# A change to a kernel

A Trainium2 kernel in raw Bass. Each change is traced through the code before it is run; then its result is given, and at the end why.

## The inputs

From the reference program:

~~~python
kernel_name = 'mk_sandwich_d1_jaxref_r8_d59c61'
~~~

The reference program's inputs, by name, type and shape:

~~~text
L0_attn_inputs: float32 [2, 1024, 128]
L0_attn_ln1_g: float32 [128]
L0_attn_ln1_b: float32 [128]
L0_attn_Wq: float32 [128, 16, 8]
L0_attn_Wk: float32 [128, 16, 8]
L0_attn_Wv: float32 [128, 16, 8]
L0_attn_Whq: float32 [16, 8, 32]
L0_attn_Whk: float32 [16, 8, 32]
L0_attn_Wo: float32 [16, 8, 128]
L0_attn_ln2_g: float32 [128]
L0_attn_ln2_b: float32 [128]
L0_attn_W1: float32 [128, 512]
L0_attn_b1: float32 [512]
L0_attn_W2: float32 [512, 128]
L0_attn_b2: float32 [128]
L0_ffn_ln1_w: float32 [4, 128]
L0_ffn_ln2_w: float32 [4, 128]
L0_ffn_wq: float32 [4, 128, 1024]
L0_ffn_wk: float32 [4, 128, 256]
L0_ffn_wv: float32 [4, 128, 256]
L0_ffn_wo: float32 [4, 1024, 128]
L0_ffn_wr: float32 [4, 128, 8]
L0_ffn_wg: float32 [4, 8, 128, 256]
L0_ffn_wu: float32 [4, 8, 128, 256]
L0_ffn_wd: float32 [4, 8, 256, 128]
~~~

## The kernel

This version passes the check below. Parts that the changes do not touch are left out, as marked.

~~~python
from contextlib import ExitStack
import numpy as np
import concourse.bass as bass
from concourse import mybir
F32 = mybir.dt.float32
F32R = mybir.dt.float32r
BF16 = mybir.dt.bfloat16
ALU = mybir.AluOpType
ACT = mybir.ActivationFunctionType
AX = mybir.AxisListType
P = 128
B, SEQ, D = 2, 1024, 128
TPB = SEQ // P
NT = B * TPB
# ... lines 15 to 18 left out
CLUSTER = 0.1
L, NH, NKV, HD, FF, E = 4, 16, 4, 64, 256, 8
GQ = NH // NKV
CG = GQ * HD + 2 * HD
# ... lines 23 to 28 stand in the diff
    def __init__(self, sem, name, kind, eps, src, out, turned=None):
        self.square = None
        self.kind, self.eps, self.src, self.out, self.turned = kind, eps, src, out, turned
        self.vec, self.act, self.ten = sem(name + "_vec"), sem(name + "_act"), sem(name + "_ten")
# ... lines 33 to 35 left out
        self.steps_vec = self.out_ready + (0 if turned is None else (8 if turned == "split" else 4))
# ... lines 37 to 40 left out
def program(nc, x_in, ln1_g, ln1_b, Wq, Wk, Wv, Whq, Whk, Wo, ln2_g, ln2_b, W1, b1, W2, b2,
            f_ln1, f_ln2, wq, wk, wv, wo, wr, wg, wu, wd, cos_in, sin_in, out, debug=None):
    with ExitStack() as ctx:
        def sem(name):
            return ctx.enter_context(nc.semaphore(name))
        def sb(name, shape, dt=F32, where=ctx):
            return where.enter_context(nc.sbuf_tensor(name, shape, dt))
# ... lines 48 to 53 stand in the diff
        tot = sb("tot", [P, NT])
        mean = sb("mean", [P, NT])
        vsum = sb("vsum", [P, NT])
        veps = sb("veps", [P, NT])
        std = sb("std", [P, NT])
        rstd = sb("rstd", [P, NT])
        ident = sb("ident", [P, P])
        identb = sb("identb", [P, P], BF16)
        blk = sb("blk", [TPB, TPB, P])
# ... lines 63 to 69 left out
        n0 = Norm(sem, "n0", "ln", 1e-5, outer, inner)
        n1 = Norm(sem, "n1", "ln", 1e-6, inner, normed, "whole")
        n2 = Norm(sem, "n2", "ln", 1e-6, inner, normed, "whole")
        n3 = Norm(sem, "n3", "ln", 1e-5, inner, normed)
        n4 = Norm(sem, "n4", "ln", 1e-5, outer, inner)
        n5 = Norm(sem, "n5", "rms", 1e-5, inner, normed, "split")
        n6 = Norm(sem, "n6", "rms", 1e-5, inner, normed, "split")
        n7 = Norm(sem, "n7", "ln", 1e-5, inner, normed)
# ... lines 78 to 106 left out
        second = ExitStack()
        xh = sb("xh", [P, NT * P], F32R, where=second)
        xl = sb("xl", [P, NT * P], F32R, where=second)
        wst = sb("wst", [P, NKV, CG], where=second)
        wah = sb("wah", [P, NKV, CG], F32R, where=second)
        wal = sb("wal", [P, NKV, CG], F32R, where=second)
        wos = sb("wos", [P, NKV, 2, D], where=second)
        cosT = sb("cosT", [P, TPB, HD], where=second)
        sinT = sb("sinT", [P, TPB, HD], where=second)
        maskq = sb("maskq", [P, P], BF16, where=second)
# ... lines 117 to 126 stand in the diff
        att = sb("att", [P, 2, 256], where=second)
        wrs = sb("wrs", [P, E], where=second)
        wrh = sb("wrh", [P, E], F32R, where=second)
        wrl = sb("wrl", [P, E], F32R, where=second)
        comb = sb("comb", [P, NT, E], where=second)
        order = sb("order", [P, E], where=second)
        est = sb("est", [P, WE], where=second)
        eh = [sb(f"eh{i}", [P, WE], F32R, where=second) for i in range(2)]
        el = [sb(f"el{i}", [P, WE], F32R, where=second) for i in range(2)]
        attn_only = ExitStack()
        rope_a = sb("rope_a", [P, 5, HD], where=attn_only)
# ... lines 138 to 145 stand in the diff
        square2 = sb("square2", [P, NT, D], where=expert_only)[:, :, :]
        rt = [sb(f"rt{i}", [P, NT, E], where=expert_only) for i in range(6)]
        r1 = [sb(f"r1_{i}", [P, NT], where=expert_only) for i in range(4)]
        gate = sb("gate", [P, 2, 512], where=expert_only)
# ... lines 150 to 153 left out
        second.close()
# ... lines 155 to 168 left out
        s_up1, s_re1, s_dn1, s_dx1 = sem("up1_in_psum"), sem("relu1"), sem("down1_in_psum"), sem("down1_added")
        s_r1, s_r2 = sem("outer1_updated"), sem("outer2_updated")
        s_cs2, s_cs1, s_c2l = sem("constants2_made"), sem("constants1_zeroed"), sem("constants2_loaded")
        s_aw, s_ew = sem("attention_weights_loaded"), sem("expert_weights_loaded")
# ... lines 173 to 179 stand in the diff
        s_cl1, s_cl2 = sem("clipped_after_attention"), sem("clipped_after_experts")
        s_rl, s_rv, s_re = sem("router_logits_in_psum"), sem("router_steps"), sem("router_exp")
        s_eh, s_el = sem("expert_weights_high"), sem("expert_weights_low")
        s_gu, s_si, s_hf, s_hh, s_hl = (sem("gate_up_in_psum"), sem("silu"), sem("hidden_full"),
# ... lines 184 to 189 stand in the diff
            for s, value in start:
                v.wait_ge(s, value)
            base, k = run * n.steps_vec, 0
            abase, tbase = run * n.steps_act, run * n.steps_ten
# ... lines 194 to 199 left out
            x = n.src
# ... lines 201 to 263 left out
        def _(sp):
# ... lines 265 to 289 left out
            with sp.Fori(0, L) as l:
                sp.wait_ge(s_cl1, l + 1)
                for g in range(NKV):
# ... lines 293 to 296 left out
                    for q in range(2):
                        for i in range(2):
                            r0 = q0 + (2 * q + i) * HD
                            sp.dma_start(wos[q * HD:(q + 1) * HD, g, i, :], wo[ds(l), r0:r0 + HD, :].rearrange("a f d -> (a f) d")).then_inc(s_aw, 16)
                sp.dma_start(wrs[:, :], wr[ds(l), :, :].rearrange("a d e -> (a d) e")).then_inc(s_aw, 16)
                with sp.Fori(0, E) as e:
                    sp.wait_ge(s_el, l * E + e + 1)
                    sp.dma_start(est[:, 0:FF], wg[ds(l), ds(e), :, :].rearrange("a e d n -> (a e d) n")).then_inc(s_ew, 16)
                    sp.dma_start(est[:, FF:2 * FF], wu[ds(l), ds(e), :, :].rearrange("a e d n -> (a e d) n")).then_inc(s_ew, 16)
                    for f in range(2):
                        sp.dma_start(est[:, 2 * FF + f * D:2 * FF + (f + 1) * D],
                                     wd[ds(l), ds(e), f * P:(f + 1) * P, :].rearrange("a e p d -> (a e p) d")).then_inc(s_ew, 16)
# ... lines 309 to 314 left out
        def _(g_):
            g = nc.gpsimd
            g_.sem_inc(s_su, 4)
            g.memset(bd[:, :, :], 0.0).then_inc(s_const, 1)
            g.memset(ident[:, :], 0.0).then_inc(s_cs1, 1)
            g.memset(blk[:, :, :], 0.0).then_inc(s_cs1, 1)
            g_.wait_ge(s_cs1, 2)
            g.affine_select(out=ident[:, :], in_=ident[:, :], compare_op=ALU.not_equal, fill=1.0, base=0,
                            pattern=[[-1, P]], channel_multiplier=1).then_inc(s_const, 1)
            g.affine_select(out=blk[:, :, :], in_=blk[:, :, :], compare_op=ALU.not_equal, fill=-1.0, base=0,
                            pattern=[[-1, TPB], [0, P]], channel_multiplier=1).then_inc(s_const, 1)
            g.memset(v32[:, :, :, :], 0.0).then_inc(s_v32c, 1)
            g_.wait_ge(s_v32c, 1)
# ... lines 328 to 331 left out
                return
            g_.wait_ge(s_r1, 1)
            g.memset(maskq[:, :], 0.0).then_inc(s_cs2, 1)
# ... lines 335 to 355 stand in the diff
                        it = (l * NKV + gg) * B + b
                        for t in range(1, TPB):
                            for kt in range(1, t + 1):
                                i = TRI[t] + kt
                                n = it * TRI[TPB] + i
                                g_.wait_ge(s_ex, n + 5)
                                if kt == 1:
                                    g_.wait_ge(s_dn, it * TPB + t + 1)
                                    before = prob[:, (i - 1) % 4, :]
                                else:
                                    g_.wait_ge(s_su, n + 4)
                                    before = psum_k[:, t % 2, :]
                                g.tensor_tensor(psum_k[:, t % 2, :], before, prob[:, i % 4, :],
                                                ALU.add).then_inc(s_su, 1 if kt > 1 else 2 + (t == 1))
                with g_.Fori(0, E // 2) as ep:
                    for ee in range(2):
                        le = (l * (E // 2) + ep) * 2 + ee
                        g_.wait_ge(s_eh, le + 1)
                        g.tensor_tensor(el[ee][:, :], est[:, :], eh[ee][:, :], ALU.subtract).then_inc(s_el, 1)
        @block.scalar
        def _(a):
            act = nc.scalar.activation
# ... lines 378 to 383 stand in the diff
            norm_scalar(a, n0)
            norm_scalar(a, n1)
            for T in range(NT):
                a.wait_ge(s_qkv, T + 1)
                act(qkv[:, T, :], psS[:, T % 4, 0:3 * P], ACT.Copy).then_inc(s_qkv_sb, 1)
            for u in range(2 * NT):
                dst = (qb, kb)[u // NT][:, u % NT, :]
                a.wait_ge(s_sma, 2 * u + 2)
                act(dst, dst, ACT.Exp).then_inc(s_sme, 1)
            a.wait_ge(s_tmc, 2)
            a.wait_ge(s_smb, 3 * 2 * NT)
            with a.Fori(0, NG1) as g:
                for b in range(B):
                    it = g * B + b
                    for t in range(TPB):
                        u, T = it * TPB + t, b * TPB + t
# ... lines 400 to 404 left out
                        act(tmq[:, :, 0:64].rearrange("p h (r n) -> p h r n", r=2),
                            qh.unsqueeze(2).broadcast_to([P, HG, 2, NB]), ACT.Copy, scale=CLUSTER).then_inc(s_tmh, 1)
                        act(tmq[:, :, 104:120].rearrange("p h (r n) -> p h r n", r=2),
                            qq.unsqueeze(2).broadcast_to([P, HG, 2, F1]), ACT.Copy, scale=float(F1) ** -0.5).then_inc(s_tmh, 1)
                        act(tmk[:, :, 0:32], kh, ACT.Copy).then_inc(s_tmh, 1)
                        act(tmk[:, :, 64:96], kh, ACT.Copy).then_inc(s_tmh, 1)
                        act(tmk[:, :, 104:112], kk, ACT.Copy).then_inc(s_tmh, 1)
                        act(tmk[:, :, 120:128], kk, ACT.Copy).then_inc(s_tmh, 1)
                        a.wait_ge(s_tt1, 2 * u + 2)
                        act(qst[:, :, t * P:(t + 1) * P], psM[:, 0, :].rearrange("p (h n) -> p h n", h=HG),
                            ACT.Copy).then_inc(s_st, 1)
                    for c in range(2):
                        for kt in range(TPB):
                            for pair in range(2):
# ... lines 419 to 421 left out
                                act(pr1[:, kt % 2, 2 * pair:2 * pair + 2, :], psS[:, 2 * pair:2 * pair + 2, :],
                                    ACT.Exp).then_inc(s_ex1, 1)
            norm_scalar(a, n2)
            for c in range(4):
                for m in range(MCH):
# ... lines 427 to 430 left out
                    act(relu1[:, c % 2, m, :], psS[:, n % 4, :], ACT.Relu, bias=b1c[:, m:m + 1]).then_inc(s_re1, 1)
# ... lines 432 to 434 left out
            norm_scalar(a, n4)
            with a.Fori(0, L) as l:
                a.wait_ge(s_aw, N_AW * l + N_AW)
# ... lines 438 to 466 stand in the diff
                with a.Fori(0, E // 2) as ep:
                    for ee in range(2):
                        le = (l * (E // 2) + ep) * 2 + ee
                        a.wait_ge(s_ew, 64 * le + 64)
                        a.wait_ge(s_yd, 4 * le + 4)
                        act(eh[ee][:, :], est[:, :], ACT.Copy).then_inc(s_eh, 1)
                        for c in range(4):
                            j = le * 4 + c
                            for f in range(2):
# ... lines 476 to 478 left out
                                act(gate[:, f, :], psS[:, f, :], ACT.Silu).then_inc(s_si, 1)
                            a.wait_ge(s_yd, j + 7)
                            for f in range(2):
                                a.wait_ge(s_hf, j * 2 + f + 3)
                                act(hidh[:, c % 2, f, :], hid[:, f, :], ACT.Copy).then_inc(s_hh, 1)
            norm_scalar(a, n7, 0)
        @block.tensor
        def _(t_):
            mm = nc.tensor.matmul
# ... lines 488 to 493 stand in the diff
            norm_tensor(t_, n1)
            t_.wait_ge(s_w1, N_W1)
            for T in range(NT):
                t_.wait_ge(n1.vec, n1.full(T // 4))
                if T >= 4:
                    t_.wait_ge(s_qkv_sb, T - 3)
                mm(psS[:, T % 4, 0:3 * P], xT[:, T * P:(T + 1) * P], w_qkv[:, :, :].rearrange("p a n -> p (a n)"),
                   start=True, stop=True).then_inc(s_qkv, 1)
            for side in range(2):
# ... lines 503 to 512 left out
                for T in range(NT):
                    u = side * NT + T
                    t_.wait_ge(s_turn_sb, side * 4 + T // 4 + 1)
                    if u >= 2:
                        t_.wait_ge(s_sma, 2 * (u - 2) + 2)
                    mm(psO[u % 2][:, :], turned[:, T * P:(T + 1) * P], bd[:, side, :], start=True, stop=True).then_inc(s_lg, 1)
            with t_.Fori(0, NG1) as g:
                for b in range(B):
# ... lines 521 to 535 left out
                    for h in range(HG):
                        for t in range(TPB):
                            m = (it * HG + h) * TPB + t
                            t_.wait_ge(s_mr1, m + 1)
                            for kc in range(2):
                                dst = psM[:, kc, :] if t % 2 == 0 else psS[:, kc, :]
# ... lines 542 to 579 left out
            for c in range(4):
                t_.wait_ge(s_on1, 4 * NG1 * B + 1)
# ... lines 582 to 586 left out
            for c in range(4):
                t_.wait_ge(s_a1s, c + 1)
                for i in range(4):
                    T = 4 * c + i
# ... lines 591 to 602 left out
            for c in range(4):
# ... lines 604 to 608 left out
                for i in range(4):
                    for m in range(MCH):
                        ins = mm(psO[c % 2][:, i * P:(i + 1) * P], relu1[:, c % 2, m, i * P:(i + 1) * P], w_dn[:, m, :],
                                 start=(m == 0), stop=(m == MCH - 1))
# ... lines 613 to 719 stand in the diff
                    ts = slice(T * P, (T + 1) * P)
                    o = psO[0][:, T * E:(T + 1) * E]
                    mm(o, xh[:, ts], wrh[:, :], start=True, stop=False)
                    mm(o, xh[:, ts], wrl[:, :], start=False, stop=False)
                    ins = mm(o, xl[:, ts], wrh[:, :], start=False, stop=True)
                ins.then_inc(s_rl, 1)
                with t_.Fori(0, E // 2) as ep:
                    for ee in range(2):
                        le = (l * (E // 2) + ep) * 2 + ee
# ... lines 729 to 759 left out
        def _(v):
            vec = nc.vector
            v.sem_inc(s_on1, 1)
            v.sem_inc(s_stv, 1)
# ... lines 764 to 770 stand in the diff
            v.sem_inc(s_hf, 2)
            v.sem_inc(s_hl, 2)
            v.sem_inc(s_yx, 2)
            v.sem_inc(s_el, 1)
# ... lines 775 to 777 left out
            norm_vector(v, n1, 0, gcol[:, 0:1], gcol[:, 1:2], start=((n0.vec, n0.steps_vec),))
            for n in range(8):
# ... lines 780 to 782 left out
                vec.tensor_copy(turned[:, (n % 4) * 512:(n % 4 + 1) * 512], psM[:, n % 2, :]).then_inc(s_turn_sb, 1)
# ... lines 784 to 789 left out
                def off(u):
                    dst = (qb, kb)[u // NT][:, u % NT, :].rearrange("p (h n) -> p h n", h=H1)
                    lg = psO[u % 2][:, :].rearrange("p (h n) -> p h n", h=H1)
                    v.wait_ge(s_lg, u + 1)
                    vec.tensor_reduce(smm[:, u % 2, :], lg, AX.X, ALU.max).then_inc(s_sma, 1)
                    v.wait_ge(s_sma, 2 * u + 1)
                    vec.tensor_tensor(dst, lg, smm[:, u % 2, :].unsqueeze(2).broadcast_to([P, H1, NB]), ALU.subtract).then_inc(s_sma, 1)
                off(softmax_from)
                for u in range(softmax_from, softmax_to):
                    if u + 1 < softmax_to:
                        off(u + 1)
                    dst = (qb, kb)[u // NT][:, u % NT, :].rearrange("p (h n) -> p h n", h=H1)
                    v.wait_ge(s_sme, u + 1)
                    vec.tensor_reduce(sms[:, u % 2, :], dst, AX.X, ALU.add).then_inc(s_smb, 1)
                    v.wait_ge(s_smb, 3 * u + 1)
                    vec.reciprocal(smr[:, u % 2, :], sms[:, u % 2, :]).then_inc(s_smb, 1)
# ... lines 806 to 810 left out
            with v.Fori(0, NG1) as g:
                for b in range(B):
# ... lines 813 to 816 left out
                    for t in range(TPB):
                        u, T = it * TPB + t, b * TPB + t
# ... lines 819 to 831 left out
                    for h in range(HG):
                        for t in range(TPB):
                            m = (it * HG + h) * TPB + t
                            v.wait_ge(s_mm1, m + 1)
                            src = psM[:, :, :] if t % 2 == 0 else psS[:, 0:2, :]
                            vec.tensor_reduce(mx1[:, h, t:t + 1], src, AX.XY, ALU.max).then_inc(s_mr1, 1)
                        v.wait_ge(s_mt1, it * HG + h + 1)
                        vec.tensor_tensor(qst[96:104, h, :].rearrange("p (t n) -> p t n", t=TPB),
                                          psO[h % 2][0:TPB, 0:P].unsqueeze(1).broadcast_to([TPB, TPB, P]),
                                          blk[0:TPB, :, :], ALU.mult).then_inc(s_mw1, 1)
                    for c in range(2):
                        o = it * 2 + c
                        v.wait_ge(s_pv1, o * TPB + TPB + 2)
                        vec.tensor_copy(osb[:, c, :], psO[c][:, :]).then_inc(s_oc1, 1)
                        v.wait_ge(s_ot1, o + 1)
                        tok = psM[:, c, :].rearrange("p (t h f) -> p t h f", t=4, h=HG)
                        vec.reciprocal(rd1[:, :, :], tok[:, :, :, F1]).then_inc(s_on1, 1)
                        v.wait_ge(s_on1, 2 * o + 2)
                        vec.tensor_tensor(attn1[:, b * TPB + 4 * c:b * TPB + 4 * c + 4, ds(g * (HG * F1), HG * F1)]
                                          .rearrange("p t (h f) -> p t h f", h=HG), tok[:, :, :, 0:F1],
                                          rd1[:, :, :].unsqueeze(3).broadcast_to([P, 4, HG, F1]), ALU.mult).then_inc(s_on1, 1)
            for c in range(4):
                v.wait_ge(s_a1t, c + 1)
                vec.tensor_copy(turned[:, c * 512:(c + 1) * 512], psM[:, c % 2, :]).then_inc(s_a1s, 1)
            for c in range(4):
                v.wait_ge(s_wo1, c + 1)
                r = inner[:, 4 * c:4 * c + 4, :].rearrange("p t d -> p (t d)")
                vec.tensor_tensor(r, r, psS[:, c, :], ALU.add).then_inc(s_wo1x, 1)
            norm_vector(v, n2, 0, gcol[:, 2:3], gcol[:, 3:4], start=((s_wo1x, 4),))
            for c in range(4):
                v.wait_ge(s_dn1, c + 1)
                r = inner[:, 4 * c:4 * c + 4, :].rearrange("p t d -> p (t d)")
                vec.tensor_tensor(r, r, psO[c % 2][:, :], ALU.add).then_inc(s_dx1, 1)
            v.wait_ge(s_dx1, 4)
            vec.tensor_tensor(inner[:, :, :], inner[:, :, :], b2r[:, :].unsqueeze(1).broadcast_to([P, NT, D]), ALU.add).then_inc(s_dx1, 1)
            norm_vector(v, n3, start=((s_dx1, 5),))
            v.wait_ge(n3.vec, n3.steps_vec)
            vec.tensor_tensor(outer[:, :, :], outer[:, :, :], normed[:, :, :], ALU.add).then_inc(s_r1, 1)
            if debug == 1:
# ... lines 871 to 925 stand in the diff
                k = 0
                def route(ins):
                    nonlocal k
# ... lines 929 to 932 left out
                def over(x):
                    return x[:, :].unsqueeze(2).broadcast_to([P, NT, E])
# ... lines 935 to 958 left out
                with v.Fori(0, E // 2) as ep:
                    for ee in range(2):
# ... lines 961 to 972 left out
                        def add(c):
# ... lines 974 to 977 left out
                            for i in range(4):
                                T = 4 * c + i
# ... lines 980 to 1002 left out
def kernel(**inputs):
# ... lines 1004 to 1008 left out
    for name, a in [(n, inputs[n]) for n in _INS] + [("rope_cos", cos), ("rope_sin", sin)]:
        a = np.ascontiguousarray(a)
        arrays[f"in_{name}"] = a
        args.append(nc.dram_tensor(f"in_{name}", a.shape, mybir.dt.from_np(a.dtype), kind="ExternalInput").ap())
    args.append(nc.dram_tensor("out_0", (B, SEQ, D), F32, kind="ExternalOutput").ap())
# ... lines 1014 to 1016 left out
~~~

## The check

Each version is built for the chip and then run in the instruction-level simulator with its race detector on. The run must end, and the outputs must be finite and agree with the reference within bounds. A version can fail by a data race, a semaphore race, a deadlock, NaN or inf, wrong values, a read of memory that it has not written, or a refusal by the build. The simulator fills memory that was never written with NaN and refuses most reads of bytes that still belong to an earlier tile. The race detector takes semaphore waits and drains, with what follows from them, as order. Queue order serves between TensorE's matmuls and transposes, except in the row-tile case below; on another engine it does not order a compute instruction's write after an earlier compute instruction's read, whatever the distance. It also counts as data races, when nothing orders them, two engines on one PSUM bank and 32-partition quadrant, reads included; two matmuls from different row tiles of one tiling mode into one bank and quadrant; and two Pool instructions in which different Q7 cores both read or both write the same 16 partitions, the cores being counted from each operand's start partition. A wait on an engine's compute instruction covers its earlier compute instructions. Most reads of SBUF or PSUM bytes last written under another tensor's name are refused, padding included.

## Change 1, to the kernel above

~~~diff
--- before.py
+++ after.py
@@ -23,6 +23,34 @@
 WE = 2 * FF + 2 * D
 TRI = [t * (t + 1) // 2 for t in range(TPB + 1)]
 NEG = -1.0e9
+def attention_order(attend, prepare):
+    places = {}
+    if prepare:
+        turns = [4 + round(60 * t / (TPB - 1)) for t in range(TPB)] if attend else [4 + 8 * t for t in range(TPB)]
+        for t, r in enumerate(turns):
+            p = turns[t - 1] + 4 if t else 0
+            for place, what in ((p, ("P", t)), (p + 1, ("H", t)), (p + 2, ("L", t)), (r, ("R", t)), (r + 7, ("N", t))):
+                places.setdefault(place, []).append(what)
+            for h in range(GQ):
+                places.setdefault(r + 2 + h, []).append(("M", t, h))
+    if not attend:
+        return [what for place in sorted(places) for what in places[place]]
+    steps = [(t, kt) for t in range(TPB) for kt in range(t + 1)]
+    order = [("S", 0, 0)]
+    for i, (t, kt) in enumerate(steps):
+        if i + 1 < len(steps):
+            order.append(("S", *steps[i + 1]))
+        order += places.get(2 * i, [])
+        order.append(("V", t, kt))
+        if kt == 0 and t > 1:
+            order.append(("D", t - 1))
+        if kt == min(3, t) and t > 0:
+            order.append(("O", t - 1))
+        order += places.get(2 * i + 1, [])
+    return order + [("D", TPB - 1), ("O", TPB - 1)]
+ORDER_PREPARE = attention_order(False, True)
+ORDER_BOTH = attention_order(True, True)
+ORDER_ATTEND = attention_order(True, False)
 def ds(i, n=1):
     return bass.ds(i, n)
 class Norm:
@@ -48,6 +76,7 @@
         psS = ctx.enter_context(nc.psum_tensor("psS", [P, 4, 512], F32))
         psO = [ctx.enter_context(nc.psum_tensor(f"psO{i}", [P, 512], F32)) for i in range(2)]
         psM = ctx.enter_context(nc.psum_tensor("psM", [P, 2, 512], F32))
+        psU, psP = psS[:, 2, :], psS[:, 3, :]
         outer = sb("outer", [P, NT, D])
         inner = sb("inner", [P, NT, D])
         normed = sb("normed", [P, NT, D])
@@ -117,10 +146,13 @@
         maskk = sb("maskk", [P, P], BF16, where=second)
         ones64 = sb("ones64", [P, HD], where=second)
         qs2 = [sb(f"qs2_{b}", [P, TPB, GQ, P], F32R, where=second) for b in range(B)]
-        ks1 = [sb(f"ks1_{b}", [P, SEQ], F32R, where=second) for b in range(B)]
-        ks2 = [sb(f"ks2_{b}", [P, SEQ], F32R, where=second) for b in range(B)]
+        ks = [sb(f"ks_{b}", [P, 2, SEQ], F32R, where=second) for b in range(B)]
+        tql = sb("tql", [P, GQ, 2, HD], F32R, where=second)
+        tkk = sb("tkk", [P, 4, HD], F32R, where=second)
+        identr = sb("identr", [P, P], F32R, where=second)
+        negidr = sb("negidr", [P, P], F32R, where=second)
         vv = [sb(f"vv_{b}", [P, TPB, HD], where=second) for b in range(B)]
-        mx2 = sb("mx2", [P, GQ], where=second)
+        mxs = sb("mxs", [P, GQ, P], F32R, where=second)
         prob = sb("prob", [P, 4, 512], where=second)
         psum_k = sb("psum_k", [P, 2, 512], where=second)
         rden = sb("rden", [P, 256], where=second)
@@ -138,8 +170,6 @@
         rope_b = sb("rope_b", [P, 5, HD], where=attn_only)
         roped = sb("roped", [P, 5, HD], where=attn_only)
         tqh = sb("tqh", [P, GQ, 2, HD], F32R, where=attn_only)
-        tql = sb("tql", [P, GQ, HD], F32R, where=attn_only)
-        tkk = sb("tkk", [P, 2, HD], F32R, where=attn_only)
         qs1 = [sb(f"qs1_{b}", [P, TPB, GQ, P], F32R, where=attn_only) for b in range(B)]
         attn_only.close()
         expert_only = ExitStack()
@@ -173,7 +203,7 @@
         s_wsh, s_wsl = sem("attention_weights_high"), sem("attention_weights_low")
         s_pj, s_rp, s_hi = sem("qkv2_in_psum"), sem("rope_steps"), sem("stack2_high")
         s_tt, s_sa = sem("stacks2_turned"), sem("stacks2_stored")
-        s_ms, s_mr, s_mt, s_mw = sem("max2_scores"), sem("max2_taken"), sem("max2_turned"), sem("max2_rows_written")
+        s_ms, s_mr, s_mt, s_mw = sem("max2_scores"), sem("max2_taken"), sem("max2_in_psum"), sem("q_low_stack_stored")
         s_qk, s_ex, s_su, s_pv = sem("scores2"), sem("exp2"), sem("probabilities_summed"), sem("pv2")
         s_dn, s_rd, s_at, s_wo, s_wx = (sem("denominator_in_psum"), sem("denominator_inverted"),
                                         sem("attention_normed"), sem("wo2_in_psum"), sem("wo2_added"))
@@ -184,6 +214,7 @@
                                         sem("hidden_high"), sem("hidden_low"))
         s_yd, s_yx = sem("down2_in_psum"), sem("down2_added")
         N_ROUTE = 18
+        N_CS2 = 9 + E + 4
         def b3(ap, n):
             return ap.unsqueeze(2).broadcast_to([P, NT, n])
         def norm_vector(v, n, run=0, gain=None, bias=None, start=()):
@@ -335,21 +366,21 @@
             g.memset(maskk[:, :], 0.0).then_inc(s_cs2, 1)
             g.memset(ones64[:, :], 1.0).then_inc(s_cs2, 1)
             g.memset(identb[:, :], 0.0).then_inc(s_cs2, 1)
-            for b in range(B):
-                g.memset(qs2[b][:, :, :, :].bitcast(F32), 0.0).then_inc(s_cs2, 1)
-                g.memset(ks2[b][:, :].bitcast(F32), 0.0).then_inc(s_cs2, 1)
+            g.memset(tql[:, :, :, :].bitcast(F32), 0.0).then_inc(s_cs2, 1)
+            g.memset(tkk[:, :, :].bitcast(F32), 0.0).then_inc(s_cs2, 1)
+            g.memset(mxs[:, :, :].bitcast(F32), 0.0).then_inc(s_cs2, 1)
+            g.tensor_scalar(identr[:, :], ident[:, :], 1.0, 1.0, ALU.mult, ALU.mult).then_inc(s_cs2, 1)
+            g.tensor_scalar(negidr[:, :], ident[:, :], -1.0, 1.0, ALU.mult, ALU.mult).then_inc(s_cs2, 1)
             for e in range(E):
                 g.memset(order[:, e:e + 1], float(E - e)).then_inc(s_cs2, 1)
-            g_.wait_ge(s_cs2, 4 + 2 * B + E)
+            g_.wait_ge(s_cs2, 9 + E)
             g.affine_select(out=identb[:, :], in_=identb[:, :], compare_op=ALU.not_equal, fill=1.0, base=0,
                             pattern=[[-1, P]], channel_multiplier=1).then_inc(s_cs2, 1)
             g.affine_select(out=maskq[:, :], in_=maskq[:, :], compare_op=ALU.is_ge, fill=NEG, base=0,
                             pattern=[[-1, P]], channel_multiplier=1).then_inc(s_cs2, 1)
             g.affine_select(out=maskk[:, :], in_=maskk[:, :], compare_op=ALU.is_ge, fill=NEG, base=0,
                             pattern=[[1, P]], channel_multiplier=-1).then_inc(s_cs2, 1)
-            g_.wait_ge(s_cs2, 4 + 2 * B + E + 3)
-            for b in range(B):
-                g.memset(ks2[b][HD:HD + GQ, :].bitcast(F32), 1.0).then_inc(s_cs2, 1)
+            g.memset(tkk[:, 2, 0:1].bitcast(F32), 1.0).then_inc(s_cs2, 1)
             with g_.Fori(0, L) as l:
                 with g_.Fori(0, NKV) as gg:
                     for b in range(B):
@@ -378,6 +409,8 @@
             a.sem_inc(s_ex1, 2)
             a.sem_inc(s_st, 1)
             a.sem_inc(s_ex, 4)
+            a.sem_inc(s_sa, 1)
+            a.sem_inc(s_mw, 1)
             a.sem_inc(s_si, 2)
             a.sem_inc(s_hh, 2)
             a.wait_ge(s_x, 16)
@@ -438,29 +471,39 @@
                 act(wah[:, :, :], wst[:, :, :], ACT.Copy).then_inc(s_wsh, 1)
                 act(wrh[:, :], wrs[:, :], ACT.Copy).then_inc(s_wsh, 1)
                 norm_scalar(a, n5, l, start=((n4.vec, n4.out_ready), (s_cl2, l + 1)))
-                with a.Fori(0, NKV) as g:
-                    for b in range(B):
-                        it = (l * NKV + g) * B + b
-                        for t in range(TPB):
-                            u = it * TPB + t
-                            a.wait_ge(s_rp, 8 * u + 5)
+                def head(order, g, b, g_next, b_next):
+                    it = (l * NKV + g) * B + b
+                    it_next = (l * NKV + g_next) * B + b_next
+                    for what, t, *more in order:
+                        u = it_next * TPB + t
+                        if what == "H":
+                            a.wait_ge(s_rp, 7 * u + 5)
                             act(tqh[:, :, :, :], roped[:, 0:GQ, :].unsqueeze(2).broadcast_to([P, GQ, 2, HD]),
                                 ACT.Copy).then_inc(s_hi, 1)
-                            act(tkk[:, 0, :], roped[:, GQ, :], ACT.Copy).then_inc(s_hi, 1)
-                            a.wait_ge(s_tt, 3 * u + 1)
-                            act(qs1[b][:, t, :, :], psM[:, 0, :].rearrange("p (h n) -> p h n", h=GQ),
+                            act(tkk[:, 0:4:3, :], roped[:, GQ:GQ + 1, :].broadcast_to([P, 2, HD]), ACT.Copy).then_inc(s_hi, 1)
+                        elif what == "R":
+                            a.wait_ge(s_tt, 2 * u + 1)
+                            act(qs1[b_next][:, t, :, :], psM[:, 0, :].rearrange("p (h n) -> p h n", h=GQ),
                                 ACT.Copy).then_inc(s_sa, 1)
-                            a.wait_ge(s_tt, 3 * u + 3)
-                            act(ks1[b][:, t * P:(t + 1) * P], psS[:, 3, 384:512], ACT.Copy).then_inc(s_sa, 1)
-                            act(ks2[b][0:HD, t * P:(t + 1) * P], psS[0:HD, 3, 384:512], ACT.Copy).then_inc(s_sa, 1)
-                        for t in range(TPB):
-                            for kt in range(t + 1):
-                                i = TRI[t] + kt
-                                n = it * TRI[TPB] + i
-                                a.wait_ge(s_qk, n + 1)
-                                a.wait_ge(s_pv, n + 1)
-                                a.wait_ge(s_su, n + 1)
-                                act(prob[:, i % 4, :], psS[:, i % 3, :], ACT.Exp, scale=float(HD) ** -0.5).then_inc(s_ex, 1)
+                            a.wait_ge(s_tt, 2 * u + 2)
+                            act(ks[b_next][:, :, t * P:(t + 1) * P], psP[:, 0:2 * P].rearrange("p (a n) -> p a n", a=2),
+                                ACT.Copy).then_inc(s_sa, 1)
+                        elif what == "N":
+                            a.wait_ge(s_mt, u + 2)
+                            act(qs2[b_next][:, t, :, :], psU.rearrange("p (h n) -> p h n", h=GQ), ACT.Copy).then_inc(s_mw, 1)
+                        elif what == "S":
+                            i = TRI[t] + more[0]
+                            n = it * TRI[TPB] + i
+                            a.wait_ge(s_qk, n + 1)
+                            a.wait_ge(s_pv, n + 1)
+                            a.wait_ge(s_su, n + 1)
+                            act(prob[:, i % 4, :], psS[:, i % 2, :], ACT.Exp, scale=float(HD) ** -0.5).then_inc(s_ex, 1)
+                head(ORDER_PREPARE, 0, 0, 0, 0)
+                with a.Fori(0, NKV - 1) as g:
+                    head(ORDER_BOTH, g, 0, g, 1)
+                    head(ORDER_BOTH, g, 1, g + 1, 0)
+                head(ORDER_BOTH, NKV - 1, 0, NKV - 1, 1)
+                head(ORDER_ATTEND, NKV - 1, 1, 0, 0)
                 norm_scalar(a, n6, l, start=((s_cl1, l + 2),))
                 a.wait_ge(s_rv, N_ROUTE * l + 2)
                 act(rt[0][:, :, :], rt[0][:, :, :], ACT.Exp).then_inc(s_re, 1)
@@ -488,6 +531,7 @@
             t_.sem_inc(s_tt1, 1)
             t_.sem_inc(s_pv1, 2)
             t_.sem_inc(s_pv, 4)
+            t_.sem_inc(s_mt, 1)
             t_.sem_inc(s_dn, 2)
             t_.sem_inc(s_yd, 8)
             t_.wait_ge(s_const, 3)
@@ -613,107 +657,117 @@
                 ins.then_inc(s_dn1, 1)
             if debug == 1:
                 return
-            t_.wait_ge(s_cs2, 4 + 2 * B + E + 3 + B)
+            t_.wait_ge(s_cs2, N_CS2)
             with t_.Fori(0, L) as l:
                 norm_tensor(t_, n5, l)
-                with t_.Fori(0, NKV) as g:
+                def project(u, t, b, g):
+                    T = b * TPB + t
                     wh = wah[:, ds(g), :].rearrange("p a n -> p (a n)")
                     wl = wal[:, ds(g), :].rearrange("p a n -> p (a n)")
-                    for b in range(B):
-                        it = (l * NKV + g) * B + b
-                        def project(t):
-                            u, T = it * TPB + t, b * TPB + t
-                            if t == 0:
-                                t_.wait_ge(n5.vec, n5.steps_vec * l + n5.steps_vec)
-                                t_.wait_ge(s_wsl, 2 * l + 2)
-                            t_.wait_ge(s_mw, u + 1)
-                            mm(psS[:, 3, 0:CG], xh[:, T * P:(T + 1) * P], wh, start=True, stop=False)
-                            mm(psS[:, 3, 0:CG], xh[:, T * P:(T + 1) * P], wl, start=False, stop=False)
-                            mm(psS[:, 3, 0:CG], xl[:, T * P:(T + 1) * P], wh, start=False, stop=True).then_inc(s_pj, 1)
-                        def turn(t):
-                            u = it * TPB + t
-                            t_.wait_ge(s_rp, 8 * u + 7)
-                            for h in range(GQ):
-                                ins = nc.tensor.transpose(psM[:, 0, h * P:(h + 1) * P],
-                                                          tqh[:, h, :, :].rearrange("p a n -> p (a n)").bitcast(F32), ident[:, :])
-                            ins.then_inc(s_tt, 1)
-                            for h in range(GQ):
-                                ins = nc.tensor.transpose(psM[0:HD, 1, h * P:(h + 1) * P], tql[:, h, :].bitcast(F32), ident[:, :])
-                            ins.then_inc(s_tt, 1)
-                            nc.tensor.transpose(psS[:, 3, 384:512], tkk[:, :, :].rearrange("p a n -> p (a n)").bitcast(F32),
-                                                ident[:, :]).then_inc(s_tt, 1)
-                        def maxima(t):
-                            u = it * TPB + t
-                            keys = (t + 1) * P
-                            t_.wait_ge(s_sa, 3 * u + 3)
-                            t_.wait_ge(s_rp, 8 * u + 8)
-                            for h in range(GQ):
-                                if keys <= 512 and h >= 2:
-                                    t_.wait_ge(s_mr, 4 * u + h - 1)
-                                if keys > 512 and h >= 1:
-                                    t_.wait_ge(s_mr, 4 * u + h)
-                                q_t = qs1[b][:, t, h, :]
-                                for k0 in range(0, keys, 512):
-                                    bank = h % 2 if keys <= 512 else k0 // 512
-                                    k1 = min(k0 + 512, keys)
-                                    mm(psM[:, bank, 0:k1 - k0], q_t, ks1[b][:, k0:k1], start=True, stop=(k1 < keys))
-                                ins = mm(psM[:, bank, k1 - k0 - P:k1 - k0], identb[:, :], maskq[:, :], start=False, stop=True)
-                                ins.then_inc(s_ms, 1)
-                            t_.wait_ge(s_mr, 4 * u + 4)
-                            nc.tensor.transpose(psS[0:GQ, 3, 0:P], mx2[:, :], ident[:, :]).then_inc(s_mt, 1)
-                        def scores2(t, kt):
-                            i = TRI[t] + kt
-                            dst = psS[:, i % 3, :]
-                            t_.wait_ge(s_ex, it * TRI[TPB] + i + 2)
-                            ks = slice(kt * P, (kt + 1) * P)
-                            mm(dst, ks1[b][:, ks], qs1[b][:, t, :, :].rearrange("p h n -> p (h n)"), start=True, stop=False)
-                            ins = mm(dst, ks2[b][:, ks], qs2[b][:, t, :, :].rearrange("p h n -> p (h n)"), start=False, stop=(kt < t))
-                            if kt == t:
-                                ins = mm(dst, identb[:, :], maskk[:, :].unsqueeze(1).broadcast_to([P, GQ, P]), start=False, stop=True)
-                            ins.then_inc(s_qk, 1)
-                        def values(t, kt):
-                            i = TRI[t] + kt
-                            n = it * TRI[TPB] + i
-                            t_.wait_ge(s_ex, n + 5)
-                            if kt == 0:
-                                t_.wait_ge(s_wx, it * TPB + t + 1)
-                            if t == 0:
-                                denominator(0)
-                            for q in range(2):
-                                ins = mm(psO[t % 2][q * HD:(q + 1) * HD, 0:256], vv[b][:, kt, :], prob[:, i % 4, q * 256:(q + 1) * 256],
-                                         start=(kt == 0), stop=(kt == t))
-                            ins.then_inc(s_pv, 1)
-                        def denominator(t):
-                            total = prob[:, 0, :] if t == 0 else psum_k[:, t % 2, :]
-                            if t > 0:
-                                t_.wait_ge(s_su, it * TRI[TPB] + TRI[t] + t + 5)
-                            for q in range(2):
-                                ins = mm(psO[t % 2][q * HD:(q + 1) * HD, 256:512], ones64[:, :], total[:, q * 256:(q + 1) * 256],
-                                         start=True, stop=True)
-                            ins.then_inc(s_dn, 1)
-                        def out_projection(t):
-                            t_.wait_ge(s_at, it * TPB + t + 1)
-                            for i in range(2):
-                                ins = mm(psO[t % 2][:, 0:D], att[:, t % 2, i * P:(i + 1) * P],
-                                         wos[:, ds(g), i, :].rearrange("p a d -> p (a d)"), start=(i == 0), stop=(i == 1))
-                            ins.then_inc(s_wo, 1)
-                        for t in range(TPB):
-                            project(t)
-                            turn(t)
-                            maxima(t)
+                    t_.wait_ge(s_sa, 2 * u + 1)
+                    mm(psP[:, 0:CG], xh[:, T * P:(T + 1) * P], wh, start=True, stop=False)
+                    mm(psP[:, 0:CG], xh[:, T * P:(T + 1) * P], wl, start=False, stop=False)
+                    mm(psP[:, 0:CG], xl[:, T * P:(T + 1) * P], wh, start=False, stop=True).then_inc(s_pj, 1)
+                def turn(u):
+                    t_.wait_ge(s_rp, 7 * u + 7)
+                    t_.wait_ge(s_mr, 4 * u + 1)
+                    for h in range(GQ):
+                        ins = mm(psM[:, 0, h * P:(h + 1) * P], tqh[:, h, :, :].rearrange("p a n -> p (a n)"), identr[:, :],
+                                 start=(h == 0), stop=(h == GQ - 1), skip_group_check=True)
+                    ins.then_inc(s_tt, 1)
+                    t_.wait_ge(s_mw, u + 1)
+                    for h in range(GQ):
+                        mm(psU[:, h * P:(h + 1) * P], tql[:, h, :, :].rearrange("p a n -> p (a n)"), identr[:, :],
+                           start=(h == 0), stop=False, skip_group_check=True)
+                    for i in range(2):
+                        ins = mm(psP[:, i * P:(i + 1) * P], tkk[:, 2 * i:2 * i + 2, :].rearrange("p a n -> p (a n)"), identr[:, :],
+                                 start=(i == 0), stop=(i == 1), skip_group_check=True)
+                    ins.then_inc(s_tt, 1)
+                def maximum(u, t, b, h):
+                    keys = (t + 1) * P
+                    if h == 0:
+                        t_.wait_ge(s_sa, 2 * u + 3)
+                    if keys <= 512 and h >= 2:
+                        t_.wait_ge(s_mr, 4 * u + h)
+                    if keys > 512 and h >= 1:
+                        t_.wait_ge(s_mr, 4 * u + h + 1)
+                    for k0 in range(0, keys, 512):
+                        bank = h % 2 if keys <= 512 else k0 // 512
+                        k1 = min(k0 + 512, keys)
+                        mm(psM[:, bank, 0:k1 - k0], qs1[b][:, t, h, :], ks[b][:, 0, k0:k1], start=True, stop=(k1 < keys))
+                    mm(psM[:, bank, k1 - k0 - P:k1 - k0], identb[:, :], maskq[:, :], start=False, stop=True).then_inc(s_ms, 1)
+                def minus_maxima(u):
+                    t_.wait_ge(s_mr, 4 * u + 5)
+                    for h in range(GQ):
+                        ins = mm(psU[:, h * P:(h + 1) * P], mxs[:, h, :], negidr[:, :], start=False, stop=(h == GQ - 1),
+                                 skip_group_check=True)
+                    ins.then_inc(s_mt, 1)
+                def scores2(it, t, kt, b):
+                    i = TRI[t] + kt
+                    if i == 0:
                         t_.wait_ge(s_mw, it * TPB + TPB + 1)
-                        steps = [(t, kt) for t in range(TPB) for kt in range(t + 1)]
-                        scores2(0, 0)
-                        for i, (t, kt) in enumerate(steps):
-                            if i + 1 < len(steps):
-                                scores2(*steps[i + 1])
-                            values(t, kt)
-                            if kt == 0 and t > 1:
-                                denominator(t - 1)
-                            if kt == min(3, t) and t > 0:
-                                out_projection(t - 1)
-                        denominator(TPB - 1)
-                        out_projection(TPB - 1)
+                    t_.wait_ge(s_ex, it * TRI[TPB] + i + 3)
+                    tile = slice(kt * P, (kt + 1) * P)
+                    mm(psS[:, i % 2, :], ks[b][:, 0, tile], qs1[b][:, t, :, :].rearrange("p h n -> p (h n)"), start=True, stop=False)
+                    ins = mm(psS[:, i % 2, :], ks[b][:, 1, tile], qs2[b][:, t, :, :].rearrange("p h n -> p (h n)"),
+                             start=False, stop=(kt < t))
+                    if kt == t:
+                        ins = mm(psS[:, i % 2, :], identb[:, :], maskk[:, :].unsqueeze(1).broadcast_to([P, GQ, P]), start=False, stop=True)
+                    ins.then_inc(s_qk, 1)
+                def values(it, t, kt, b):
+                    i = TRI[t] + kt
+                    t_.wait_ge(s_ex, it * TRI[TPB] + i + 5)
+                    if kt == 0:
+                        t_.wait_ge(s_wx, it * TPB + t + 1)
+                    if t == 0:
+                        denominator(it, 0)
+                    for q in range(2):
+                        ins = mm(psO[t % 2][q * HD:(q + 1) * HD, 0:256], vv[b][:, kt, :], prob[:, i % 4, q * 256:(q + 1) * 256],
+                                 start=(kt == 0), stop=(kt == t))
+                    ins.then_inc(s_pv, 1)
+                def denominator(it, t):
+                    total = prob[:, 0, :] if t == 0 else psum_k[:, t % 2, :]
+                    if t > 0:
+                        t_.wait_ge(s_su, it * TRI[TPB] + TRI[t] + t + 5)
+                    for q in range(2):
+                        ins = mm(psO[t % 2][q * HD:(q + 1) * HD, 256:512], ones64[:, :], total[:, q * 256:(q + 1) * 256],
+                                 start=True, stop=True)
+                    ins.then_inc(s_dn, 1)
+                def out_projection(it, t, g):
+                    t_.wait_ge(s_at, it * TPB + t + 1)
+                    for i in range(2):
+                        ins = mm(psO[t % 2][:, 0:D], att[:, t % 2, i * P:(i + 1) * P],
+                                 wos[:, ds(g), i, :].rearrange("p a d -> p (a d)"), start=(i == 0), stop=(i == 1))
+                    ins.then_inc(s_wo, 1)
+                def head(order, g, b, g_next, b_next):
+                    it = (l * NKV + g) * B + b
+                    it_next = (l * NKV + g_next) * B + b_next
+                    for what, t, *more in order:
+                        u = it_next * TPB + t
+                        if what == "P":
+                            project(u, t, b_next, g_next)
+                        elif what == "R":
+                            turn(u)
+                        elif what == "M":
+                            maximum(u, t, b_next, *more)
+                        elif what == "N":
+                            minus_maxima(u)
+                        elif what == "S":
+                            scores2(it, t, *more, b)
+                        elif what == "V":
+                            values(it, t, *more, b)
+                        elif what == "D":
+                            denominator(it, t)
+                        elif what == "O":
+                            out_projection(it, t, g)
+                t_.wait_ge(n5.vec, n5.steps_vec * l + n5.steps_vec)
+                t_.wait_ge(s_wsl, 2 * l + 2)
+                head(ORDER_PREPARE, 0, 0, 0, 0)
+                with t_.Fori(0, NKV - 1) as g:
+                    head(ORDER_BOTH, g, 0, g, 1)
+                    head(ORDER_BOTH, g, 1, g + 1, 0)
+                head(ORDER_BOTH, NKV - 1, 0, NKV - 1, 1)
+                head(ORDER_ATTEND, NKV - 1, 1, 0, 0)
                 norm_tensor(t_, n6, l)
                 t_.wait_ge(n6.vec, n6.steps_vec * l + n6.steps_vec)
                 for T in range(NT):
@@ -764,7 +818,7 @@
             v.sem_inc(s_mr1, 2)
             v.sem_inc(s_mw1, 2)
             v.sem_inc(s_oc1, 2)
-            v.sem_inc(s_mw, 1)
+            v.sem_inc(s_mr, 1)
             v.sem_inc(s_wx, 2)
             v.sem_inc(s_cl1, 1)
             v.sem_inc(s_cl2, 1)
@@ -871,55 +925,65 @@
                 return
             norm_vector(v, n4, start=((s_r1, 1),))
             v.wait_ge(s_c2l, 32)
-            v.wait_ge(s_cs2, 4 + 2 * B + E + 3 + B)
+            v.wait_ge(s_cs2, N_CS2)
             with v.Fori(0, L) as l:
                 v.wait_ge(s_wsh, 2 * l + 2)
                 vec.tensor_tensor(wal[:, :, :], wst[:, :, :], wah[:, :, :], ALU.subtract).then_inc(s_wsl, 1)
                 vec.tensor_tensor(wrl[:, :], wrs[:, :], wrh[:, :], ALU.subtract).then_inc(s_wsl, 1)
                 norm_vector(v, n5, l, fcol[:, ds(l)])
-                with v.Fori(0, NKV) as g:
-                    for b in range(B):
-                        it = (l * NKV + g) * B + b
-                        for t in range(TPB):
-                            u = it * TPB + t
+                def head(order, g, b, g_next, b_next):
+                    it = (l * NKV + g) * B + b
+                    it_next = (l * NKV + g_next) * B + b_next
+                    for what, t, *more in order:
+                        u, tau = it_next * TPB + t, it * TPB + t
+                        if what == "P":
                             v.wait_ge(s_pj, u + 1)
-                            pr = psS[:, 3, 0:5 * HD].rearrange("p (h f) -> p h f", h=5)
+                            pr = psP[:, 0:5 * HD].rearrange("p (h f) -> p h f", h=5)
                             c_t = cosT[:, t, :].unsqueeze(1).broadcast_to([P, 5, HD])
                             s_lo = sinT[:, t, 0:HD // 2].unsqueeze(1).broadcast_to([P, 5, HD // 2])
                             s_hi_ = sinT[:, t, HD // 2:HD].unsqueeze(1).broadcast_to([P, 5, HD // 2])
                             vec.tensor_tensor(rope_a[:, :, :], pr, c_t, ALU.mult).then_inc(s_rp, 1)
                             vec.tensor_tensor(rope_b[:, :, 0:HD // 2], pr[:, :, HD // 2:HD], s_lo, ALU.mult).then_inc(s_rp, 1)
                             vec.tensor_tensor(rope_b[:, :, HD // 2:HD], pr[:, :, 0:HD // 2], s_hi_, ALU.mult).then_inc(s_rp, 1)
-                            vec.tensor_copy(vv[b][:, t, :], psS[:, 3, 5 * HD:6 * HD]).then_inc(s_rp, 1)
-                            v.wait_ge(s_rp, 8 * u + 4)
+                            vec.tensor_copy(vv[b_next][:, t, :], psP[:, 5 * HD:6 * HD]).then_inc(s_rp, 1)
+                            v.wait_ge(s_rp, 7 * u + 4)
                             vec.tensor_tensor(roped[:, :, :], rope_a[:, :, :], rope_b[:, :, :], ALU.add).then_inc(s_rp, 1)
+                        elif what == "L":
                             v.wait_ge(s_hi, 2 * u + 2)
-                            vec.tensor_tensor(tql[:, :, :], roped[:, 0:GQ, :], tqh[:, :, 0, :], ALU.subtract).then_inc(s_rp, 1)
+                            vec.tensor_tensor(tql[:, :, 1, :], roped[:, 0:GQ, :], tqh[:, :, 0, :], ALU.subtract).then_inc(s_rp, 1)
                             vec.tensor_tensor(tkk[:, 1, :], roped[:, GQ, :], tkk[:, 0, :], ALU.subtract).then_inc(s_rp, 1)
-                            v.wait_ge(s_tt, 3 * u + 2)
-                            vec.tensor_copy(qs2[b][0:HD, t, :, :], psM[0:HD, 1, :].rearrange("p (h n) -> p h n", h=GQ)).then_inc(s_rp, 1)
-                            for h in range(GQ):
-                                v.wait_ge(s_ms, 4 * u + h + 1)
-                                keys = (t + 1) * P
-                                if keys <= 512:
-                                    src = psM[:, h % 2, 0:keys]
-                                else:
-                                    src = psM[:, :, :].rearrange("p a n -> p (a n)")[:, 0:keys]
-                                vec.tensor_reduce(mx2[:, h:h + 1], src, AX.X, ALU.max).then_inc(s_mr, 1)
-                            v.wait_ge(s_mt, u + 1)
-                            vec.tensor_tensor(qs2[b][HD:HD + GQ, t, :, :], psS[0:GQ, 3, 0:P].unsqueeze(1).broadcast_to([GQ, GQ, P]),
-                                              blk[0:GQ, 0:GQ, :], ALU.mult).then_inc(s_mw, 1)
-                        for t in range(TPB):
-                            tau, T = it * TPB + t, b * TPB + t
-                            v.wait_ge(s_dn, tau + 3)
-                            if t == 0:
-                                v.wait_ge(s_pv, it * TRI[TPB] + 5)
-                            vec.reciprocal(rden[:, :], psO[t % 2][:, 256:512]).then_inc(s_rd, 1)
-                            v.wait_ge(s_rd, tau + 1)
-                            vec.tensor_tensor(att[:, t % 2, :], psO[t % 2][:, 0:256], rden[:, :], ALU.mult).then_inc(s_at, 1)
+                        elif what == "M":
+                            h, keys = more[0], (t + 1) * P
+                            if h == 0:
+                                v.wait_ge(s_mt, u + 1)
+                            v.wait_ge(s_ms, 4 * u + h + 1)
+                            if keys <= 512:
+                                src = psM[:, h % 2, 0:keys]
+                            else:
+                                src = psM[:, :, :].rearrange("p a n -> p (a n)")[:, 0:keys]
+                            vec.tensor_reduce(mxs[:, h, 0:1], src, AX.X, ALU.max).then_inc(s_mr, 1)
+                        elif what == "D":
+                            normalise(it, t)
+                        elif what == "O":
                             v.wait_ge(s_wo, tau + 1)
                             v.wait_ge(s_wx, tau + 2)
-                            vec.tensor_tensor(inner[:, T, :], inner[:, T, :], psO[t % 2][:, 0:D], ALU.add).then_inc(s_wx, 1)
+                            vec.tensor_tensor(inner[:, b * TPB + t, :], inner[:, b * TPB + t, :], psO[t % 2][:, 0:D],
+                                              ALU.add).then_inc(s_wx, 1)
+                        elif what == "V" and t == 0:
+                            normalise(it, 0)
+                def normalise(it, t):
+                    v.wait_ge(s_dn, it * TPB + t + 3)
+                    if t == 0:
+                        v.wait_ge(s_pv, it * TRI[TPB] + 5)
+                    vec.reciprocal(rden[:, :], psO[t % 2][:, 256:512]).then_inc(s_rd, 1)
+                    v.wait_ge(s_rd, it * TPB + t + 1)
+                    vec.tensor_tensor(att[:, t % 2, :], psO[t % 2][:, 0:256], rden[:, :], ALU.mult).then_inc(s_at, 1)
+                head(ORDER_PREPARE, 0, 0, 0, 0)
+                with v.Fori(0, NKV - 1) as g:
+                    head(ORDER_BOTH, g, 0, g, 1)
+                    head(ORDER_BOTH, g, 1, g + 1, 0)
+                head(ORDER_BOTH, NKV - 1, 0, NKV - 1, 1)
+                head(ORDER_ATTEND, NKV - 1, 1, 0, 0)
                 v.wait_ge(s_wx, (l * NKV * B + NKV * B) * TPB + 2)
                 vec.tensor_scalar(inner[:, :, :], inner[:, :, :], 100.0, -100.0, ALU.min, ALU.max).then_inc(s_cl1, 1)
                 norm_vector(v, n6, l, fcol[:, ds(l + L)])
~~~

### Trace

1. The diff, in order.
- `attention_order` and three order lists.
- `psU, psP` name psS banks 2 and 3.
- `ks` replaces ks1/ks2; `tql`, `tkk`, `identr`, `negidr`, `mxs` join `second`; old tql/tkk leave `attn_only`.
- Semaphores are renamed; N_CS2 is added.
- Pool: new memsets and two tensor_scalar.
- ACT: s_sa and s_mw start at 1; `head`.
- PE: s_mt starts at 1; transposes become F32R matmuls; `head`.
- Vector: s_mr starts at 1; `head`, `normalise`.

2. Space per partition. `ks` equals ks1+ks2 (16 KiB over both b). Added to second: tql 2048, tkk 1024, identr and negidr 1024, mxs 2048 less mx2's 16. `attn_only` loses 1536. Printed tensors come to about 24 + 5 + 131 + 38 = 198 KiB, against about 208 usable. The left-out lines keep the total open, but printed lines leave some 10 KiB.

3. Constants. Before the Pool wait: maskq, maskk, ones64, identb, tql, tkk, mxs, identr, negidr make 9, plus E, matching `9 + E`. Three affine_select and `tkk[:, 2, 0:1]` make 4 more, matching N_CS2. The partial tkk memset follows the full one through that wait. `ident` is complete by then: the Pool has passed s_r1, whose chain goes through PE, which waited for s_const 3. PE and vector wait N_CS2; ACT first writes tkk after s_rp, which follows it. All Pool operands are SBUF and start at partition 0.

4. Algebra. tkk slots are kh, kl, [1,0..], kh. ACT's `0:4:3` selects slots 0 and 3, two slots as the broadcast needs. Hence ks[:,0] = (kh; kl), and ks[:,1] = one at row 0, zeros in 1..63, kh at 64..127. tql slot 0 is zero, slot 1 is ql, so psU = (0; ql). `mxs` as lhsT against negidr gives row 0 = -max and zeros elsewhere. qs2·ks[:,1] = -max + ql·kh; qs1·ks[:,0] = qh·kh + qh·kl. All 128 rows of qs2 and ks are written, so the removed memsets are not missed.

5. Do the unfinished groups in one bank lose sums? psU: h=0 has start=True and clears the bank's bits; h=1..3 find them clear and overwrite, setting them. `minus_maxima` has start=False and adds in all 512 columns. Between them PE writes psM, psP, psS 0/1 and psO, never bank 2. That is the first_mm rule in the Trainium skill's PSUM page. psM and psP use the same form with disjoint columns. Sums survive.

6. Order list. With attend, turns are 4,13,21,30,38,47,55,64. Trip t=0: P 0, H 1, L 2, R 4, M 6..9, N 11. t=1: P 8, H 9, L 10, R 13, N 20. t=7: P 59, R 64, M 66..69, N 71. The 36 steps cover places 0..71, so nothing is dropped. In PREPARE N(0) at 11 precedes R(1) at 12.

7. Preparation semaphores. s_rp: 4 + 1 + 2 = 7 per u, matching 7u+4, 7u+5, 7u+7. s_hi 2 per u. s_tt 2 per u. s_sa 1+2 per u: project(u) waits 2u+1 (earlier copies done), maximum waits 2u+3 (its own done). s_mr 1+4 per u: turn waits 4u+1, all old maxima. For h=2 with short keys it waits 4u+2, meaning h=0 is reduced; long keys h=1 waits 4u+2, same. minus_maxima 4u+5 means four. s_mt 1+1: ACT waits u+2, vector h=0 waits u+1 before rewriting mxs. s_mw 1+1: turn u+1, scores at i=0 it*8+9, all eight. For u=0, 9 and 63 these hold alike, since it_next advances by one through prepare, pairs and the last BOTH.

8. Can L(u+1) overwrite tql or tkk while PE reads? project(u+1) sits after turn(u) on PE; vector P(u+1) waits s_pj u+2, covering turn(u); H and L follow through s_rp and s_hi. Closed for tqh too. Vector's roped write after its own read in L(u): s_pj u+2 implies project's s_sa 2u+3, implying ACT R(u), implying s_tt, implying PE saw s_rp 7u+7. Ordered.

9. Double-buffered heads. While b=0 is attended, vector writes vv[1], and ACT writes ks[1], qs1[1], qs2[1]. Their last readers are the previous b=1 scores and values, earlier on PE than project, whose s_pj gates the writes. Within a head, R(t+1) writes ks columns beyond those maximum(t) reads. Between layers, project follows n5.vec.

10. Scores now use two banks. s_ex starts at 4, so `i + 3` means exp(i-2) finished: bank i%2 is free. 36 is even, so parity holds across heads. ACT's s_pv n+1 means values n-4 finished, freeing prob. ACT reads psS 0/1, psU and psP only after PE increments; PE rewrites only after s_ex, s_mw, s_sa. Vector reads psP before s_rp 7u+4. No bank is shared at once.

11. Value side. D(t) is issued at V(t+1,0), after all values of t; `normalise` waits s_dn tau+3 with initial 2. rden rewrite: D(t+1) on PE follows O(t), which waits s_at for t, so the old read is over. att slot t%2: vector already waited s_wo for t-2. V(t,0) waits wx tau+1, that is O(t-2) added. At a head's start the same holds with O(6) and O(7).

12. Deadlock? All three engines walk one list and each wait names an item earlier or a producer within the same item: P (PE, vector), H ACT, L vector, R (PE, ACT), M (PE, vector), N (PE, ACT), S (PE, ACT). V(0,0) needs S(0,0); O(t-1) needs normalise at V(0,0) or D. Pool's s_dn for t needs D(t-2), earlier than V(t,1). No cycle.

13. Aliases and legality. Constants that must last (zero slot, the one, mxs zeros) stand in `second`, untouched by expert_only. qs1, tqh, roped are rewritten each layer before reads. n6 waits s_cl1, after all wx. tensor_reduce max writes F32R, a 4-byte type and a max rather than a sum; a builder refusal is not shown. PSUM operands go only to PE, ACT, vector.

14. Weighing. Nothing printed fails. The riskiest new access is L's write of tql beside turn(u)'s read, closed by `v.wait_ge(s_pj, u + 1)`. Residual doubt lies in left-out space lines, in builder checks on F32R and in `skip_group_check`. The forecast is a pass.

Verdict before the run: it passes the check (chance of passing: 83 in 100).

### Result

The version passed the check.

## Why change 1 passed

A near version deadlocked:

~~~text
DeadlockException: Deadlock detected!
simulate(): machine quiescent with 15 timeline(s) still parked — deadlock:
  Core 0: PE waits for DVE, DVE waits for PE.
  The program has branches, so an instruction said to be still to come may never run.
  Core 0: PE is stuck at I-5666 (Matmult, kernel.py:675): max2_taken (Sem177) is 0 and must be >= 1. DVE I-11145 (TensorReduce, kernel.py:964) would add 1, but DVE is stuck at it; 127 more instructions would add to it.
[cut]
~~~

From that version to this one:

~~~diff
--- before.py
+++ after.py
@@ -819,5 +819,5 @@
             v.sem_inc(s_mw1, 2)
             v.sem_inc(s_oc1, 2)
-            v.sem_inc(s_mw, 1)
+            v.sem_inc(s_mr, 1)
             v.sem_inc(s_wx, 2)
             v.sem_inc(s_cl1, 1)
~~~

The easiest place to break is the reuse of `psM` bank 0. `turn(u)` now waits `t_.wait_ge(s_mr, 4 * u + 1)` before writing it, so that the four maxima of the previous tile have been read. At u = 0 there is no previous tile, and the 1 must come from `v.sem_inc(s_mr, 1)`.

The near version kept `v.sem_inc(s_mw, 1)` there instead. Its message shows PE at a Matmult with `max2_taken` 0, needing 1, and DVE at the TensorReduce that would add it. That reduce waits `v.wait_ge(s_ms, 4 * u + h + 1)`, raised by `maximum`, which PE issues after `turn`. The DVE side of this cycle is read from the code, as the message does not name its semaphore. The 127 further instructions fit four printed heads of 32 reduces, 128 in all.

With the start value every count is exact: `minus_maxima` waits `4 * u + 5`, and the short-key h = 2 waits `4 * u + 2`, meaning h = 0 is reduced. `s_mw` also needs just one initial increment, now ACT's `a.sem_inc(s_mw, 1)`. In the near version the vector's extra one would let `t_.wait_ge(s_mw, u + 1)` pass one copy early; that effect was not run. The rule, from code and message: a wait on the previous trip's work that the first trip does not skip, and whose first threshold is above 0, needs its start value from outside the cycle.

On a chip. No chip run of this version is shown, and a pass in the simulator leaves that open.

The trace in hindsight. The forecast was right. Step 7 decided it: `s_mr` as 1 + 4 per u against turn's 4u+1, with `s_mw` and `s_mt` as 1 + 1. Step 12 then found no cycle, though it did not name the start values on which that rests.

Step 11 is false in "D(t) is issued at V(t+1,0), after all values of t". D(0) is issued inside `values(it, 0, 0, b)`, before its matmuls, which is why `normalise` also waits `v.wait_ge(s_pv, it * TRI[TPB] + 5)`; D(7) stands at the end of the order.

Step 2 rested partly on left-out lines. The pass settles its space doubt and step 14's doubts over F32R and `skip_group_check` for this check.

To carry over. When a change adds a wait on the previous tile's count or moves who pre-increments a semaphore, add up all start values of that semaphore and test the first trip's threshold against them, then check that later thresholds still mean the intended instruction.
